# A change to a kernel

A Trainium2 kernel in raw Bass. Each change is traced through the code before it is run; then its result is given, and at the end why.

## The inputs

From the reference program:

~~~python
kernel_name = 'mk_xattn_ffn_d1_seqx_r4_c7e211'
~~~

The reference program's inputs, by name, type and shape:

~~~text
x: float32 [4, 512, 1024]
ctx_4096: float32 [4, 64, 1024]
L0_xattn_Wq: float32 [1536, 1024]
L0_xattn_Wk: float32 [384, 1024]
L0_xattn_Wv: float32 [384, 1024]
L0_xattn_Wo: float32 [1024, 1536]
L0_ffn_w_gate: float32 [2752, 1024]
L0_ffn_w_up: float32 [2752, 1024]
L0_ffn_w_down: float32 [1024, 2752]
~~~

## The kernel

This version passes the check below. Parts that the changes do not touch are left out, as marked.

~~~python
from contextlib import ExitStack
import concourse.bass as bass
from concourse import mybir
ALU = mybir.AluOpType
ACT = mybir.ActivationFunctionType
F32 = mybir.dt.float32
F16 = mybir.dt.float16
BF16 = mybir.dt.bfloat16
AX = mybir.AxisListType
P = 128
B = 4
T = 512
C = 64
S = T + C
D = 1024
KD = D // P
HD = 96
KV = 4
G = 4
H = KV * G
TT = T // P
ST = TT + 1
QC = 3
# ... lines 24 to 26 left out
AREA = 186368
# ... lines 28 to 30 left out
EV = 16
I = 2752
QI = I // B
GU = 11
GU_LAST = 2 * QI - (GU - 1) * P
DN = 2
# ... lines 37 to 40 left out
MAGIC = 1.5 * 2.0 ** 23
TILES = B * TT
NUNIT = GU + DN
def unit_shape(n):
    return (P if n < GU - 1 else GU_LAST, D) if n < GU else (P, I)
# ... lines 46 to 51 left out
CUT = 11 * P
HALF = QC * D // 2
# ... lines 54 to 61 stand in the diff
def out_units(kv):
    return [("WO", kv, t, h) for h in range(2) for t in range(TT)]
# ... lines 64 to 69 stand in the diff
    if b == B:
        side = labelled(b - 1, (SCALES + o[2][2:6], o[2][6:] + o[3])[j])
        if j == 0:
            return [], values, side
        gates = [("G", n) for n in range(FIRST_GATES)]
        return side[:1] + gates[:-1], values, side[1:2] + gates[-1:] + side[2:]
    if b == 0:
        before, first = {}, {0: LATE_KEYS, 1: q[1][:1], 2: q[1][1:2], 3: q[1][2:], 4: q[2][:1], 5: q[2][1:2],
# ... lines 78 to 84 stand in the diff
                12: o[1][6:] + q[0][:1], 13: q[0][1:2] + k[:2], 14: q[0][2:] + k[2:4], 15: k[4:] + o[2][:3]}
    else:
        then = {7: o[0][:4], 8: q[3][:1] + o[0][4:5], 9: o[0][5:] + q[3][1:2], 10: q[3][2:] + o[1][:1], 11: o[1][1:4],
                12: o[1][4:6], 13: o[1][6:], 14: o[2][:1], 15: o[2][1:2]}
    side = labelled(b - 1, before.get(j, [])) + labelled(b, first.get(j, []) + then.get(j, []))
# ... lines 90 to 126 left out
OUT_USES = [(b, kv, h) for b in range(B) for kv in range(KV) for h in range(2)]
# ... lines 128 to 146 left out
NG_UNITS = B * NUNIT
def halves_of(u):
    return 1 if u < GU else 2
def weight_units():
    g, units = 0, []
    for b in range(B):
        first, last = WEIGHTS_IN[b]
        for i in range(UNITS[b]):
            part = first + (last - first) * (i + 0.4) / UNITS[b]
# ... lines 156 to 158 left out
def split_items():
# ... lines 160 to 164 left out
    items += [(used(0, ("WO", kv, 0, h)) - 12, ("o", kv, h)) for kv in range(KV) for h in range(2)]
    return items
def staged_items():
    items = sorted(weight_units() + split_items())
    return [(0.0, i) for i in (("wv", 0), ("wv", 1), ("q", 0, 1), ("q", 0, 2))] + items
# ... lines 170 to 186 stand in the diff
PIECES = 4
TOKEN_AT = (-36.0, -26.0, -11.0, -2.0)
TOKEN_HI = (-26.5, -16.5, 9.0, 11.5)
TOKEN_TURN = (0.3, 4.5, 16.0, 20.0)
def stage_events():
    act, dve, sp = [], [], []
    done, split, lifted, kept = {0: 0.0, 1: 0.0, 2: 0.0, 3: 0.0}, 0.0, 0.0, [0.0, 0.0]
    for n, (t, i) in enumerate(STAGE):
# ... lines 195 to 206 left out
        g, halves = i[1], item_halves(i)
# ... lines 208 to 225 left out
def token_events(b):
    q = filled_at(b, ("Q", KV - 1, QC - 1))
    act, dve, pool, sp = [], [], [], []
    for t in range(TT):
        s, hi = q + TOKEN_AT[t], q + TOKEN_HI[t]
        sp += [(s - 8.0, "tokens", b, t), (q + TOKEN_TURN[t], "turn_tokens", b, t)]
# ... lines 232 to 240 stand in the diff
    pool = []
    for o in (o for step in ORDER for o in step):
        t = END[o]
        if o[0] == "S":
# ... lines 245 to 292 left out
    for n, use in enumerate(QUERY_USES):
        if direct(use):
            sp.append((filled_at(*QUERY_USES[n - 2]) + 0.3, "query_w", n))
    for n, (b, kv, h) in enumerate(OUT_USES):
# ... lines 297 to 300 left out
    b, kv, h = OUT_USES[n]
    return b, ("WO", kv, TT - 1, h)
ACT_ORDER, DVE_ORDER, POOL_ORDER, SP_ORDER = engine_events()
def splits_before(n, slot):
    return sum(1 for i, use in enumerate(QUERY_USES[:n]) if not direct(use) and i % 2 == slot)
def loads_before(use):
    n = QUERY[use]
# ... lines 308 to 313 stand in the diff
    return (None, KEYS[2 * c + 1]) if c < 2 else (0, LATE_KEYS[-1])
class Area:
    def __init__(self, nc, ctx, size):
        self.nc = nc
        ctx.enter_context(nc.sbuf_tensor("area", [P, size // 4], F32))
        self.base, self.size = nc.sbuf_base - size, size
        self.end, self.at = 0, {}
    def place(self, name, shape, dt, start):
        size = WIDTH[dt]
        for n in shape[1:]:
            size *= n
        self.at[name], self.end = start, -(-(start + size) // 32) * 32
        assert self.end <= self.size, name
        return self.nc.alloc_sbuf_tensor_at(name, shape, dt, offset=self.base + start)
    def take(self, name, shape, dt):
        return self.place(name, shape, dt, self.end)
class Kept:
    def __init__(self, nc, ctx):
        def sb(name, shape, dt):
            return ctx.enter_context(nc.sbuf_tensor(name, shape, dt))
        def sem(name):
            return ctx.enter_context(nc.semaphore(name))
        self.ident = sb("ident", [P, P], F32)
        self.minus_half = sb("minus_half", [P, TT], F32)
        self.s_w = sb("s_w", [P, B * NUNIT], F32)
        self.s_row = sb("s_row", [B * NUNIT, P], F32)
        self.w_first = sb("w_first", [P, 4 * QC * D], BF16)
        self.area = Area(nc, ctx, AREA)
# ... lines 342 to 346 left out
        self.ctx_lo = sem("ctx_lo")
        self.g_done = sem("g_done")
        self.w_out = sem("w_out")
# ... lines 350 to 353 left out
        self.s_row_up = sem("s_row_up")
def attention_tensors(area):
# ... lines 356 to 368 stand in the diff
        ("p_nat", [P, NN, 2 * S], F16),
        ("pT", [P, 2, PB, T], F16),
        ("x_acc", [P, TT, D], F32),
        ("wo2", [P, 2, 2, HALF], F16),
# ... lines 373 to 378 left out
def attention_phase(nc, ctx, x, ctxT, wqT, wkT, wvT, woT, w_gu, w_dn, x2, wq_c, wo_c, gu_q, dn_q, kept,
                    tensors, ffn):
    def sem(name):
        return ctx.enter_context(nc.semaphore(name))
    ident, minus_half, s_w, s_row = kept.ident, kept.minus_half, kept.s_w, kept.s_row
    w_first, w_first_in, x2_out = kept.w_first, kept.w_first_in, kept.x2_out
    (xc, xh, xnT, wq2, w_in, w_int, w_t, v_hi, v_lo, q2, k2, p_f, p_nat, pT, x_acc, wo2, o2, o3, stats, small) = tensors
    xnT_hi, xnT_lo = xnT[:, 0:KD, :], xnT[:, KD:2 * KD, :]
# ... lines 387 to 393 stand in the diff
    w_amax, w_inv = small[:, 40:42], small[:, 42:43]
    ps_g, ps_s = kept.ps_g, kept.ps_s
    ps_o = ctx.enter_context(nc.psum_tensor("ps_o", [P, 512], F32))
    x_lo_s, ctx_lo, g_done, pv_done, acc_done = kept.x_lo_s, kept.ctx_lo, kept.g_done, kept.pv_done, kept.acc_done
    w_out, w_turned, w_stored, s_row_up = kept.w_out, kept.w_turned, kept.w_stored, kept.s_row_up
    consts = sem("consts")
    dconsts = sem("dconsts")
# ... lines 401 to 406 stand in the diff
    e_out = sem("e_out")
    h_up = sem("h_up")
# ... lines 409 to 431 left out
    ctx_hi = sem("ctx_hi")
    v_up = sem("v_up")
    v_done = sem("v_done")
# ... lines 435 to 438 left out
    def bank(use):
        return ps_g[AT[use] % NG]
    def filled(eng, use):
        eng.wait_ge(g_done, AT[use] + 1)
    def evacuated(eng, use):
        kind = use[1][0]
        if kind == "WO":
            eng.wait_ge(acc_done, ADDED[use] + 1)
        elif kind == "ST":
            eng.wait_ge(s_row_up, 1)
        elif kind == "V":
            eng.wait_ge(v_done, VALUE[use] + 1)
        else:
            eng.wait_ge(ev_lo, SPLIT[use] + 1)
    def tile_no(b, t):
# ... lines 454 to 459 stand in the diff
        return xh[:, t % 2, :]
    def head(b, j):
# ... lines 462 to 467 left out
        kv, g = group_of(j)
# ... lines 469 to 471 left out
    def scores(t):
        return ps_s[t % 2][:, 0:S]
    def staged(eng, n):
        eng.wait_ge(w_in_s[n % 2], (n // 2 + 1) * EV)
# ... lines 476 to 482 stand in the diff
        kind, *a = STAGE[n][1]
        if kind == "wv":
            cols = slice(a[0] * HALF, (a[0] + 1) * HALF)
            return wv_hi[:, cols], wv_lo[:, cols]
        if kind == "q":
# ... lines 488 to 503 stand in the diff
    def queries_ready(eng, b, kv, g):
        src = None if b == 0 and kv == 0 else (b - 1 if kv == 0 else b)
        if g == G - 1:
            eng.wait_ge(q_moved, (head(b, 0) // G + kv + 1) * QC * EV)
        else:
            evacuated(eng, (src, ("Q", kv, g)))
    def sync(sp):
        def stage(n):
            if n >= 2:
# ... lines 513 to 519 stand in the diff
            elif kind == "wv":
                rows, cols, src = P, HALF, wvT[:, a[0] * HALF:(a[0] + 1) * HALF]
            elif kind == "q":
# ... lines 523 to 529 stand in the diff
            if kind == "q":
                slot = (a[0] * QC + a[1]) % 2
# ... lines 532 to 542 left out
        def out_w(n):
            _, kv, h = OUT_USES[n]
            filled(sp, out_done(n - 2))
            sp.wait_ge(wo_kept[h], KV * EV)
# ... lines 547 to 553 stand in the diff
            sp.dma_start(dst.rearrange("(p m) e -> p (m e)", m=4), w_t[:, at:at + width]).then_inc(w_stored[k % 2], EV)
        def tokens(b, t):
# ... lines 556 to 562 stand in the diff
            sp.wait_ge(x_lo_s, tile_no(b, t) + 1)
            if b is not None and t == 0:
# ... lines 565 to 574 stand in the diff
            sp.dma_start(x_acc[:], x[b * T:(b + 1) * T, :].rearrange("(t p) d -> p t d", p=P)).then_inc(acc_in, EV)
        def turn_p(b, j, t):
# ... lines 577 to 581 left out
        def move_q(b, kv):
            evacuated(sp, (b, ("Q", kv, QC - 1)))
            for c in range(QC):
                sp.dma_start(q2[32 * c:32 * c + 32, kv % 2, :, G - 1, :], q2[HD:P, kv % 2, :, c, :]).then_inc(
                    q_moved, EV)
        def move_k(b):
# ... lines 588 to 590 left out
            for c in range(QC):
                sp.dma_start(k2[32 * c:32 * c + 32, :, G - 1, :], k2[HD:P, :, c, :]).then_inc(k_moved, EV)
        def move_o(b, kv):
            sp.wait_ge(o_lo_s, head(b, kv * G + HEADS.index(G - 1)) + 1)
            for c in range(QC):
                sp.dma_start(o2[HD:P, kv % 2, :, c, :], o3[32 * c:32 * c + 32, :, :]).then_inc(o_moved, EV)
        def store_x(b, h):
            sp.wait_ge(acc_done, ADDED[b, ("WO", KV - 1, TT - 1, h)] + 1)
            c = slice(h * 512, (h + 1) * 512)
            sp.dma_start(x2[b * T:(b + 1) * T, c].rearrange("(t p) d -> p t d", p=P), x_acc[:, :, c]).then_inc(
# ... lines 601 to 607 stand in the diff
            sp.dma_start(w_first[:, first * D:end * D].rearrange("p (n e) -> p n e", e=D // 4),
                         gu_q[first:end].rearrange("u (i p) e -> p (u i) e", p=P)).then_inc(w_first_in, EV)
        run = {"stage": stage, "cache": cache, "query_w": query_w, "out_w": out_w, "keep": keep,
               "tokens": tokens, "turn_tokens": turn_tokens, "context": context, "residual": residual,
               "turn_p": turn_p, "move_q": move_q, "move_k": move_k,
               "move_o": move_o, "store_x": store_x, "first_gates": first_gates, **ffn["sync"](sp)}
# ... lines 614 to 619 stand in the diff
        tokens(None, 3)
        sp.dma_start(early_wq, wqT[0, :, 0:D]).then_inc(e_in[0], EV)
# ... lines 622 to 634 left out
    def gpsimd(pool):
# ... lines 636 to 644 left out
        def tokens_lo(b, t, h):
            lo, x, hi = [a[:, o + h * 512:o + (h + 1) * 512] for a, o in
                         ((halves(b, t), D), (token_tile(b, t), 0), (halves(b, t), 0))]
            if h == 0:
                pool.wait_ge(x_hi_s, tile_no(b, t) + 1)
# ... lines 650 to 659 stand in the diff
            pool.wait_ge(inv_done, tile(b, j, t) + 1)
            nc.gpsimd.tensor_scalar(f, f, inv_sum[:, j % 2, t:t + 1], P_UP, ALU.mult, ALU.mult).then_inc(p_scaled, 1)
        def chances_lo(b, j, t):
            f, h = p_f[:, tile(b, j, t) % NF, :], p_nat[:, t % NN, :]
            pool.wait_ge(p_high, tile(b, j, t) + 1)
            nc.gpsimd.tensor_tensor(h[:, S + C:2 * S], f[:, 0:T], h[:, 0:T], ALU.subtract)
            nc.gpsimd.tensor_tensor(h[:, S:S + C], f[:, T:S], h[:, T:S], ALU.subtract).then_inc(p_low, 1)
        run = {"power": power, "tokens_lo": tokens_lo, "context_lo": context_lo, "scaled": chances_scaled, "low": chances_lo,
               **ffn["gpsimd"](pool)}
# ... lines 669 to 674 stand in the diff
            run[what](*a)
    def tensor(pe):
# ... lines 677 to 679 left out
        def three(o, pairs, first, last):
            for i, (l_hi, l_lo, r_hi, r_lo) in enumerate(pairs):
                nc.tensor.matmul(o, l_hi, r_hi, start=(first and i == 0), stop=False)
                nc.tensor.matmul(o, l_hi, r_lo, start=False, stop=False)
                mm = nc.tensor.matmul(o, l_lo, r_hi, start=False, stop=(last and i == len(pairs) - 1))
            if last:
                mm.then_inc(g_done, 1)
        def chunks(part, n):
            return range(part * KD // n, (part + 1) * KD // n)
        def k_proj(use, part, n):
            b, (_, q, h, *_) = use
            if part == 0:
# ... lines 692 to 698 stand in the diff
            ws = [(c, slice(c * QC * P + q * P, c * QC * P + (q + 1) * P)) for c in chunks(part, n)]
            three(o, [(wk_hi[:, w], wk_lo[:, w], xnT_hi[:, c, s], xnT_lo[:, c, s]) for c, w in ws],
                  part == 0, part == n - 1)
        def v_proj(use, part, n):
            b, (_, s) = use
# ... lines 704 to 717 stand in the diff
        def q_proj(use, part, n):
            b, (_, kv, q) = use
            slot = (kv * QC + q) % 2
            if part == 0:
# ... lines 722 to 727 left out
                if kv == 0 and q == 0:
                    for t in range(TT):
                        pe.wait_ge(xn_turned[t], EV if b is None else b * EV + 2 * EV)
# ... lines 731 to 735 left out
        def out_proj(use, part, n):
            b, (_, kv, t, h) = use
            if t == 0 and h == 0:
                pe.wait_ge(o_lo_s, head(b, (kv + 1) * G))
                pe.wait_ge(o_moved, (b * KV + kv + 1) * QC * EV)
            if t == 0:
                if b:
                    pe.wait_ge(wo_in[h], ((b - 1) * KV + kv + 1) * EV)
# ... lines 744 to 750 left out
        def turn_scales(use, part, n):
            pe.wait_ge(w_small, smalls(B * NUNIT, 0))
            claim(use)
            nc.tensor.transpose(bank(use)[0:B * NUNIT, 0:P], s_w[:], ident[:]).then_inc(g_done, 1)
        def score_tile(b, j, t):
            kv, g = group_of(j)
            if t == 0:
                queries_ready(pe, b, kv, g)
                if kv == G - 1:
                    pe.wait_ge(k_moved, (b + 1) * QC * EV)
# ... lines 761 to 767 left out
            for i, (l, hl) in enumerate(((qh, 0), (qh, 1), (ql, 0))):
                nc.tensor.matmul(o[:, 0:T], l, k2[0:HD, hl, kv, 0:T], start=(i == 0), stop=(i == 2))
                mm = nc.tensor.matmul(o[:, T:S], l, k2[0:HD, hl, kv, T:S], start=(i == 0), stop=(i == 2))
            mm.then_inc(s_done, 1)
        def pv_tile(b, j, t):
            kv = j // G
            if t == 0:
                if j == 0:
                    evacuated(pe, values_use(b))
                if head(b, j):
                    pe.wait_ge(o_lo_s, head(b, j))
                for i in range(TT):
# ... lines 780 to 787 stand in the diff
                mm.then_inc(pv_done, 1)
        unit = {"K": k_proj, "V": v_proj, "Q": q_proj, "WO": out_proj, "ST": turn_scales}
        pe.wait_ge(consts, 3)
        pe.wait_ge(dconsts, 3)
# ... lines 792 to 795 left out
        for step in ORDER:
            for kind, b, *a in step:
# ... lines 798 to 805 left out
                else:
                    u, part = a
                    unit[u[0]]((b, u), part, parts(u))
    def scalar(act):
        DOWN = 1.0 / W_UP
        def w_split(n):
# ... lines 812 to 821 left out
            nc.scalar.activation(split_to(n)[0], split_from(n), ACT.Copy, scale=W_UP).then_inc(h_up, 1)
        def early_split(i):
            act.wait_ge(e_in[i], EV)
            hi, src = ((wq2[:, 0, 0, :], early_wq), (wk_hi, early_wk))[i]
            nc.scalar.activation(hi, src, ACT.Copy, scale=W_UP).then_inc(e_up, 1)
        def lift(g, h):
# ... lines 828 to 834 stand in the diff
            filled(act, use)
            if u[0] == "ST":
                nc.scalar.activation(s_row[:], bank(use)[0:B * NUNIT, 0:P], ACT.Copy).then_inc(s_row_up, 1)
            elif u[0] == "Q":
                nc.scalar.activation(q2[:, u[1] % 2, 0, u[2], :], bank(use)[:], ACT.Copy,
                                     scale=DOWN * SCALE).then_inc(ev_hi, 1)
            elif u[0] == "K":
                _, c, h, *_ = u
                nc.scalar.activation(k2[:, 0, c, h * (S // 2):(h + 1) * (S // 2)], bank(use)[:, 0:S // 2], ACT.Copy,
# ... lines 844 to 855 stand in the diff
            if n >= NF:
# ... lines 857 to 859 left out
        def chances_hi(b, j, t):
# ... lines 861 to 866 left out
            nc.scalar.activation(p_nat[:, t % NN, 0:S], p_f[:, tile(b, j, t) % NF, :], ACT.Copy).then_inc(p_high, 1)
        def out_hi(b, j):
# ... lines 869 to 872 left out
            if g == G - 1 and head(b, j) >= G:
                act.wait_ge(o_moved, (head(b, j) // G) * QC * EV)
            nc.scalar.activation(out_rows(j)[0], ps_o[0:HD, :], ACT.Copy, scale=1.0 / P_UP).then_inc(o_hi_s, 1)
        def tokens_hi(b, t):
            act.wait_ge(ln_y, tile_no(b, t) + 1)
# ... lines 878 to 893 stand in the diff
        tokens_hi(None, 2)
        tokens_hi(None, 3)
        evac(None, PRO[0])
# ... lines 897 to 907 left out
    def vector(dve):
        DOWN = 1.0 / W_UP
        def w_split(n):
            hi, lo = split_to(n)
            dve.wait_ge(h_up, split_no(n))
            nc.vector.scalar_tensor_tensor(lo, split_from(n), W_UP, hi, ALU.mult, ALU.subtract).then_inc(h_out, 1)
        def early_split(i):
            dve.wait_ge(e_up, i + 1)
            hi, lo, src = ((wq2[:, 0, 0, :], wq2[:, 0, 1, :], early_wq), (wk_hi, wk_lo, early_wk))[i]
            nc.vector.scalar_tensor_tensor(lo, src, W_UP, hi, ALU.mult, ALU.subtract).then_inc(e_out, 1)
        def norm_stats(b, t):
            first = tile_no(b, t) * 4
            dve.wait_ge(x_in[t], EV if b is None else b * EV + 2 * EV)
            for h in range(2):
                nc.vector.bn_stats(stats[:, h, :], token_tile(b, t)[:, h * 512:(h + 1) * 512]).then_inc(ln_st, 1)
            dve.wait_ge(ln_st, first + 2)
            dve.nop(nofuse=True)
            nc.vector.bn_aggr(mean_var[:, t, :], stats[:]).then_inc(ln_st, 1)
            dve.wait_ge(ln_st, first + 3)
            nc.vector.tensor_scalar(var_eps[:, t:t + 1], mean_var[:, t, 1:2], EPS, None, ALU.add).then_inc(ln_st, 1)
        def norm_tokens(b, t):
            dve.wait_ge(ln_pow, tile_no(b, t) + 1)
            nc.vector.tensor_scalar(token_tile(b, t), token_tile(b, t), mean_var[:, t, 0:1], rstd[:, t:t + 1],
                                    ALU.subtract, ALU.mult).then_inc(ln_y, 1)
        def evac(b, u):
# ... lines 933 to 943 stand in the diff
                _, kv, q = u
                nc.vector.scalar_tensor_tensor(q2[:, kv % 2, 1, q, :], bank(use)[:], DOWN * SCALE,
                                               q2[:, kv % 2, 0, q, :], ALU.mult, ALU.subtract).then_inc(ev_lo, 1)
            else:
                _, c, h, *_ = u
                s = slice(h * (S // 2), (h + 1) * (S // 2))
                nc.vector.scalar_tensor_tensor(k2[:, 1, c, s], bank(use)[:, 0:S // 2], DOWN, k2[:, 0, c, s],
                                               ALU.mult, ALU.subtract).then_inc(ev_lo, 1)
# ... lines 952 to 958 left out
        def out_lo(b, j):
            hi, lo = out_rows(j)
            dve.wait_ge(o_hi_s, head(b, j) + 1)
            nc.vector.scalar_tensor_tensor(lo, ps_o[0:HD, :], 1.0 / P_UP, hi, ALU.mult, ALU.subtract).then_inc(
                o_lo_s, 1)
# ... lines 964 to 976 stand in the diff
            dve.wait_ge(w_small, smalls(g, halves))
            if halves == 2:
                nc.vector.tensor_tensor(w_amax[0:rows, 0:1], w_amax[0:rows, 0:1], w_amax[0:rows, 1:2],
                                        ALU.max).then_inc(w_small, 1)
                dve.wait_ge(w_small, smalls(g, 3))
            nc.vector.tensor_scalar(s, w_amax[0:rows, 0:1], 1.0 / QMAX, S_MIN, ALU.mult, ALU.max).then_inc(w_small, 1)
            dve.wait_ge(w_small, smalls(g + 1, -1))
            nc.vector.reciprocal(w_inv[0:rows, :], s).then_inc(w_small, 1)
        def round_off(g, h):
            n = ITEM["w", g]
# ... lines 987 to 993 stand in the diff
            rows, _ = unit_part(g, h)
            at, width = turned_to(k)
            dve.wait_ge(w_out, k + 1)
# ... lines 997 to 999 left out
            nc.vector.transpose(w_t[0:rows, at:at + width].rearrange("p (m k c) -> p m k c", m=4, c=32),
                                w_int[0:rows, 0:width].rearrange("p (k c m) -> p m k c", c=32, m=4)).then_inc(w_turned, 1)
        def add_out(b, u):
            use = (b, u)
            _, kv, t, h = u
# ... lines 1005 to 1009 left out
            xs = x_acc[:, t, h * 512:(h + 1) * 512]
            nc.vector.scalar_tensor_tensor(xs, bank(use)[:], 1.0 / (W_UP * W_UP), xs, ALU.mult,
                                           ALU.add).then_inc(acc_done, 1)
# ... lines 1013 to 1019 stand in the diff
        run["begin"]()
# ... lines 1021 to 1043 left out
def ffn_phase(nc, ctx, x2, s_d, gu_q, dn_q, kept, out):
    NR = 4
# ... lines 1046 to 1051 left out
    def sem(name):
        return ctx.enter_context(nc.semaphore(name))
    place, at = kept.area.place, kept.area.at
    w_first, w_first_in, minus_half = kept.w_first, kept.w_first_in, kept.minus_half
    w_gu0 = w_first[:, 0:GU * D].rearrange("p (n e) -> p n e", n=4 * GU)
    x_ln = place("x_ln", [P, D], F32, at["xc"])
    x_int = place("x_int", [P, D], BF16, kept.area.end)
# ... lines 1059 to 1066 stand in the diff
    g_sb = place("g_sb", [P, 2, 512], F32, kept.area.end)
    u_sb = place("u_sb", [P, 2, 512], F32, kept.area.end)
    h_sb = place("h_sb", [P, I], F32, kept.area.end)
# ... lines 1070 to 1076 stand in the diff
    rstd = sb("rstd2", [P, 1], F32)
    x_max = sb("x_max", [P, 1], F32)
# ... lines 1079 to 1117 left out
    def sync_steps(sp):
        def ln_tile(t):
# ... lines 1120 to 1126 stand in the diff
            if isinstance(t, int) and t == 0:
                sp.wait_ge(kept.pv_done, B * H)
# ... lines 1129 to 1131 left out
        def x_transpose(t):
            sp.wait_ge(x_q, t + 2)
            first = isinstance(t, int) and t < 2
            if not first:
                sp.wait_ge(gu_done, t * NUSE)
            elif t == 1:
                sp.wait_ge(kept.pv_done, B * H)
            sp.nop(nofuse=True)
# ... lines 1140 to 1146 stand in the diff
            if q == 3:
                sp.wait_ge(kept.w_turned, turned)
                sp.wait_ge(kept.pv_done, B * H)
            for parity in range(2):
                sp.wait_ge(kept.w_stored[parity], stores_before(turned, parity) * EV)
            first, end = i * GU // PIECES, (i + 1) * GU // PIECES
            sp.dma_start(w_gu[:, ((q - 1) * GU + first) * 4:((q - 1) * GU + end) * 4, :],
                         gu_q[q * GU + first:q * GU + end].rearrange("u (i p) e -> p (u i) e", p=P)).then_inc(gu_in[q], EV)
# ... lines 1155 to 1157 left out
        def scales_in():
# ... lines 1159 to 1161 left out
            for q in range(B):
                sp.dma_start(s_gu[:, q * GU:(q + 1) * GU, :], rows[q, 0:GU, :].partition_broadcast(P)).then_inc(
                    s_gu_in[q], EV)
            for q in range(B):
                sp.dma_start(s_dn[:, q * DN * P:(q + 1) * DN * P].rearrange("p (u c) -> p u c", u=DN),
                             rows[q, GU:NUNIT, :].partition_broadcast(P)).then_inc(s_dn_in[q], EV)
        return {"ln_tile": ln_tile, "res_tile": res_tile, "x_transpose": x_transpose, "load_gates": load_gates,
                "scales_out": scales_out, "scales_in": scales_in}
    def sync(sp):
# ... lines 1171 to 1180 left out
        def load_down(q):
            c, n = q % 2, B * DN // 2
            first = q // 2 * n
            sp.dma_start(w_dn[:, c, first * 4:(first + n) * 4, :],
                         dn_q[c, first:first + n].rearrange("u (i p) e -> p (u i) e", p=P)).then_inc(dn_in[q], EV)
# ... lines 1186 to 1211 left out
    def gate_group(pe, t, n, x):
# ... lines 1213 to 1216 left out
        for k in range(KD):
            mm = nc.tensor.matmul(ps_gu[n % NR][:, 0:nb * 32], x[:, k, :], w[:, n0:n0 + nb, k * 32:(k + 1) * 32],
                                  start=(k == 0), stop=(k == KD - 1))
        mm.then_inc(gu_done, 1)
# ... lines 1221 to 1229 left out
    def tensor(pe):
        first_gate = tensor_steps(pe)
        def gates(t):
# ... lines 1233 to 1235 left out
        def down(t, first=False):
            pe.wait_ge(h_turned, t * EV + EV)
            for h in range(2):
                pe.wait_ge(d_read, t * 2 + (h + 1))
                for c in range(IC):
# ... lines 1241 to 1243 left out
                    mm = nc.tensor.matmul(ps_d[h][:], hT[0:rows, c, :],
                                          w_dn[0:rows, c // KC, 16 * h:16 * h + 16, c % KC * 32:(c % KC + 1) * 32],
                                          start=(c == 0), stop=(c == IC - 1))
                mm.then_inc(d_done, 1)
# ... lines 1248 to 1256 left out
    def scalar(act):
# ... lines 1258 to 1262 left out
        def gates(t):
# ... lines 1264 to 1269 left out
    def vector_steps(dve):
        def x_stats(t):
            s = t * NX
            dve.wait_ge(ln_in, t * EV + EV)
            for h in range(2):
                nc.vector.bn_stats(stats[:, h, :], x_ln[:, h * 512:(h + 1) * 512]).then_inc(x_small, 1)
            dve.wait_ge(x_small, s + 2)
            dve.nop(nofuse=True)
            nc.vector.bn_aggr(mean_var[:], stats[:]).then_inc(x_small, 1)
            dve.wait_ge(x_small, s + 3)
            nc.vector.tensor_scalar(var_eps[:], mean_var[:, 1:2], EPS, None, ALU.add).then_inc(x_small, 1)
        def x_norm(t):
# ... lines 1282 to 1286 left out
            nc.vector.tensor_reduce(x_max[:], x_ln[:], AX.X, ALU.max, apply_absolute_value=True).then_inc(x_small, 1)
# ... lines 1288 to 1291 left out
        def x_quant(t, turned=None):
# ... lines 1293 to 1307 left out
    def vector(dve):
# ... lines 1309 to 1338 left out
        def gates(t, nxt=None, turned=None, first=False):
# ... lines 1340 to 1354 left out
        def h_part(t, turned=None):
# ... lines 1356 to 1386 left out
        gates(0, first=True)
# ... lines 1388 to 1406 left out
def kernel_program(nc, x, ctxT, wqT, wkT, wvT, woT, w_gu, w_dn, out):
# ... lines 1408 to 1413 left out
    with ExitStack() as ctx:
        kept = Kept(nc, ctx)
# ... lines 1416 to 1419 left out
        with nc.Block() as block:
            @block.sync
            def _(sp):
# ... lines 1423 to 1425 left out
            def _(pool):
# ... lines 1427 to 1429 left out
            def _(pe):
# ... lines 1431 to 1433 left out
            def _(act):
# ... lines 1435 to 1437 left out
            def _(dve):
                attention[4](dve)
                ffn[4](dve)
def kernel(**inputs):
# ... lines 1442 to 1448 left out
    rows = [[kv * G * HD + (c * HD + i if i < HD else 3 * HD + 32 * c + i - HD) for c in range(QC) for i in range(P)]
            for kv in range(KV)]
# ... lines 1451 to 1459 left out
    gate, up, down = f("L0_ffn_w_gate"), f("L0_ffn_w_up"), f("L0_ffn_w_down")
    part = lambda w, q, a, e: w[q * QI + a:q * QI + e]
# ... lines 1462 to 1470 left out
~~~

## The check

Each version is built for the chip and then run in the instruction-level simulator with its race detector on. The run must end, and the outputs must be finite and agree with the reference within bounds. A version can fail by a data race, a semaphore race, a deadlock, NaN or inf, wrong values, a read of memory that it has not written, or a refusal by the build. The simulator fills memory that was never written with NaN and refuses most reads of bytes that still belong to an earlier tile.

## Change 1, to the kernel above

~~~diff
--- before.py
+++ after.py
@@ -54,8 +54,9 @@
 UNITS = (5, 17, 17, 13)
 WEIGHTS_IN = ((0.45, 1.0), (0.0, 1.0), (0.0, 1.0), (0.0, 0.75))
 KEYS = [("K", c, h) for c in range(QC) for h in range(2)]
-VALUES = [("V", ST - 1)] + [("V", s) for s in range(TT)]
-PRO = VALUES + [("Q", 0, 0), ("Q", 0, 1)] + KEYS[:2] + [("Q", 0, 2)] + KEYS[2:4]
+VALUES = [("V", s) for s in range(TT)]
+PAIR = ("V", TT)
+PRO = [PAIR] + VALUES + [("Q", 0, 0), ("Q", 0, 1)] + KEYS[:2] + [("Q", 0, 2)] + KEYS[2:4]
 SCALES = [("ST",)]
 FIRST_GATES = 4
 LATE_KEYS = [(*u, 0) for u in KEYS[4:]]
@@ -64,6 +65,7 @@
 def side_work(s):
     b, j = divmod(s, H)
     q = [[("Q", kv, c) for c in range(QC)] for kv in range(KV)]
+    pair = [PAIR] if b % 2 == 0 else []
     o = [out_units(kv) for kv in range(KV)]
     v, k = VALUES, KEYS
     values = [("PV", *divmod(s - 2, H), t) for t in range(ST)] if 2 <= s < B * H + 2 else []
@@ -78,7 +80,7 @@
                              6: q[2][2:] + o[0][:1]}
     else:
         before = {0: o[2][3:6], 1: o[2][6:], 3: o[3][:1], 4: o[3][1:4], 5: o[3][4:]}
-        first = {0: q[1][:1], 1: v[:2], 2: v[2:], 3: q[1][1:], 4: q[2][:1], 6: q[2][1:]}
+        first = {0: q[1][:1], 1: pair + v[:2 - len(pair)], 2: v[2 - len(pair):], 3: q[1][1:], 4: q[2][:1], 6: q[2][1:]}
     if b < B - 1:
         a = 1 if b == 0 else 0
         then = {7: o[0][a:5], 8: q[3][:1] + o[0][5:6] + q[3][1:2], 9: o[0][6:] + q[3][2:], 10: o[1][:3], 11: o[1][3:6],
@@ -170,17 +172,30 @@
 STAGE = staged_items()
 ITEM = {i: n for n, (_, i) in enumerate(STAGE)}
 FIRST = 4
+def weight_table():
+    at = [n for n, (_, i) in enumerate(STAGE) if i[0] == "w"]
+    table = []
+    for q in range(B):
+        down = [k for k in range(NUNIT) if at[q * NUNIT + k] % 2 == 0][-DN:]
+        gates, downs = iter(range(GU)), iter(range(GU, NUNIT))
+        table += [(q, next(downs if k in down else gates)) for k in range(NUNIT)]
+    return table
+UNIT = weight_table()
+def halves_at(g):
+    return halves_of(UNIT[g][1])
 def item_halves(i):
-    return halves_of(i[1] % NUNIT) if i[0] == "w" else 1
+    return halves_at(i[1]) if i[0] == "w" else 1
 def lifts(g, half=0):
-    return sum(halves_of(i % NUNIT) for i in range(g)) + half + 1
+    return sum(halves_at(i) for i in range(g)) + half + 1
 def split_no(n):
     return sum(1 for _, i in STAGE[:n + 1] if i[0] != "w")
 def smalls(g, k):
-    return sum(2 * halves_of(i % NUNIT) + 1 for i in range(g)) + k
-TURNS = [(g, h) for g in range(NG_UNITS) for h in range(halves_of(g % NUNIT))]
+    return sum(2 * halves_at(i) + 1 for i in range(g)) + k
+TURNS = [(g, h) for g in range(NG_UNITS) for h in range(halves_at(g))]
 def wide(k):
-    return halves_of(TURNS[k][0] % NUNIT) == 2
+    return halves_at(TURNS[k][0]) == 2
+def gates_turned(q):
+    return TURNS.index((UNIT.index((q, GU - 1)), 0)) + 1
 def stores_before(k, parity):
     return (k - parity + 1) // 2
 LAND, LATE, KEPT, TURN = 6.0, 5.0, 8.0, 6.0
@@ -232,9 +247,10 @@
         dve += [(s, "stats", b, t), (s + 8.0, "norm", b, t)]
         pool += [(s + 2.5, "power", b, t), (hi + 2.5, "tokens_lo", b, t, 0), (hi + 4.5, "tokens_lo", b, t, 1)]
         act.append((hi, "tokens_hi", b, t))
-    sp.append((q + 15.0, "context", b))
-    act.append((q + 24.0, "context_hi", b))
-    pool.append((q + 25.5, "context_lo", b))
+    for i in range(2 if b % 2 else 1):
+        sp.append((q + 15.0 + 9.0 * i, "context", b, i))
+        act.append((q + 24.0 + 9.0 * i, "context_hi", b, i))
+        pool.append((q + 25.5 + 9.0 * i, "context_lo", b, i))
     return act, dve, pool, sp
 def engine_events():
     act, dve, sp = stage_events()
@@ -308,6 +324,10 @@
     return sum(1 for i, u in enumerate(QUERY_USES[:n]) if direct(u) and i % 2 == n % 2)
 def values_use(b):
     return (None if b == 0 else b), VALUES[-1]
+def pair_use(b):
+    return (None if b < 2 else 2), PAIR
+def contexts(b, i=0):
+    return b + 1 + b // 2 + i + 2 if b is not None else i + 1
 def keys_use(b, c):
     if b:
         return b - 1, KEYS[2 * c + 1]
@@ -356,13 +376,13 @@
     shapes = (
         ("xc", [P, 2, D], F32),
         ("xh", [P, 2, 2 * D], F16),
-        ("xnT", [P, 2 * KD, S], F16),
+        ("xnT", [P, 2 * KD, S + C], F16),
         ("wq2", [P, 2, 2, D], F16),
-        ("w_in", [P, 2, I], F32),
+        ("w_in", [P, I + HALF], F32),
         ("w_int", [P, CUT], BF16),
         ("w_t", [P, 2 * D], BF16),
-        ("v_hi", [P, ST, KV, HD], F16),
-        ("v_lo", [P, ST, KV, HD], F16),
+        ("v_hi", [P, ST + 1, KV, HD], F16),
+        ("v_lo", [P, ST + 1, KV, HD], F16),
         ("q2", [P, 2, 2, G, T], F16),
         ("k2", [P, 2, KV, S], F16),
         ("p_f", [P, NF, S], F32),
@@ -387,7 +407,7 @@
     wk_hi, wk_lo, wv_hi, wv_lo = [w_first[:, i * 3072:(i + 1) * 3072].bitcast(F16) for i in range(4)]
     early = pT[:].rearrange("p j m t -> p (j m t)").bitcast(F32)
     early_wk, early_wq = early[:, 0:3072], early[:, 3072:3072 + D]
-    ctx_in = xc[:, 0, 0:KD * C].rearrange("p (k c) -> p k c", k=KD)
+    ctx_in, ctx_in2 = [xc[:, i, 0:KD * C].rearrange("p (k c) -> p k c", k=KD) for i in range(2)]
     mean_var = small[:, 0:8].rearrange("p (t c) -> p t c", t=TT)
     var_eps, rstd = small[:, 8:12], small[:, 12:16]
     sums, inv_sum, neg_max = [small[:, a:a + 8].rearrange("p (j t) -> p j t", j=2) for a in (16, 24, 32)]
@@ -401,6 +421,7 @@
     x_in = [sem(f"x_in{t}") for t in range(TT)]
     acc_in = sem("acc_in")
     ctx_in_s = sem("ctx_in_s")
+    ctx_in2_s = sem("ctx_in2_s")
     w_in_s = [sem(f"w_in_s{i}") for i in range(2)]
     e_in = [sem(f"e_in{i}") for i in range(2)]
     e_up = sem("e_up")
@@ -454,6 +475,8 @@
         return t if b is None else (b + 1) * TT + t
     def token_tile(b, t):
         return x_acc[:, t, :] if b is None else xc[:, t % 2, :]
+    def context_tile(b, i):
+        return ctx_in2 if b is None and i else ctx_in
     def halves(b, t):
         if b is None and t >= 2:
             return p_nat[:].rearrange("p n s -> p (n s)")[:, (t - 2) * 2 * D:(t - 1) * 2 * D]
@@ -476,7 +499,7 @@
     def freed(eng, n):
         kind, *a = STAGE[n][1]
         if kind == "w":
-            eng.wait_ge(w_out, lifts(a[0], halves_of(a[0] % NUNIT) - 1))
+            eng.wait_ge(w_out, lifts(a[0], halves_at(a[0]) - 1))
         else:
             eng.wait_ge(h_out, split_no(n))
     def split_to(n):
@@ -488,16 +511,18 @@
             slot = (a[0] * QC + a[1]) % 2
             return wq2[:, slot, 0, :], wq2[:, slot, 1, :]
         return wo2[:, a[1], 0, :], wo2[:, a[1], 1, :]
+    def slot_of(n):
+        return w_in[:, I:] if n % 2 else w_in[:, 0:I]
     def split_from(n):
-        return w_in[:, n % 2, 0:split_to(n)[0].shape[-1]]
+        return slot_of(n)[:, 0:split_to(n)[0].shape[-1]]
     def use_of(n):
         kind, *a = STAGE[n][1]
         if kind == "q":
             return (None if a[0] == 0 else 0), ("Q", *a)
         return 0, ("WO", a[0], 0, a[1])
     def unit_part(g, h):
-        rows, cols = unit_shape(g % NUNIT)
-        return rows, slice(h * CUT, min((h + 1) * CUT, cols)) if g % NUNIT >= GU else slice(0, cols)
+        rows, cols = unit_shape(UNIT[g][1])
+        return rows, slice(h * CUT, min((h + 1) * CUT, cols)) if halves_at(g) == 2 else slice(0, cols)
     def turned_to(k):
         g, h = TURNS[k]
         return (0, CUT) if wide(k) else ((k % 2) * D, D)
@@ -513,7 +538,7 @@
                 freed(sp, n - 2)
             kind, *a = STAGE[n][1]
             if kind == "w":
-                q, u = divmod(a[0], NUNIT)
+                q, u = UNIT[a[0]]
                 rows, cols = unit_shape(u)
                 src = (w_gu[q * 2 * QI + u * P:q * 2 * QI + u * P + rows, :] if u < GU
                        else w_dn[q * DN * P + (u - GU) * P:q * DN * P + (u - GU + 1) * P, :])
@@ -523,7 +548,7 @@
                 rows, cols, src = P, D, wqT[a[0], :, a[1] * D:(a[1] + 1) * D]
             else:
                 rows, cols, src = P, HALF, woT[a[0], :, a[1] * HALF:(a[1] + 1) * HALF]
-            sp.dma_start(w_in[0:rows, n % 2, 0:cols], src).then_inc(w_in_s[n % 2], EV)
+            sp.dma_start(slot_of(n)[0:rows, 0:cols], src).then_inc(w_in_s[n % 2], EV)
         def cache(n):
             kind, *a = STAGE[n][1]
             freed(sp, n)
@@ -547,7 +572,7 @@
             sp.dma_start(wo2[:, h, :, :], wo_c[kv, h]).then_inc(wo_in[h], EV)
         def keep(k):
             g, h = TURNS[k]
-            q, u = divmod(g, NUNIT)
+            q, u = UNIT[g]
             at, width = turned_to(k)
             dst = gu_q[q * GU + u] if u < GU else dn_q[h, q * DN + (u - GU)]
             sp.wait_ge(w_turned, k + 1)
@@ -556,7 +581,7 @@
             if b is not None:
                 sp.wait_ge(x_lo_s, tile_no(b, t) - 1)
                 if t == 0:
-                    sp.wait_ge(ctx_lo, b + 1)
+                    sp.wait_ge(ctx_lo, contexts(b) - 1)
             row = t * P if b is None else (b + 1) * T + t * P
             sp.dma_start(token_tile(b, t), x[row:row + P, :]).then_inc(x_in[t], EV)
         def turn_tokens(b, t):
@@ -565,10 +590,12 @@
                 filled(sp, (b, ("Q", KV - 1, QC - 1)))
             sp.nop(nofuse=True)
             sp.dma_start_transpose(xnT[:, :, t * P:(t + 1) * P], halves(b, t)).then_inc(xn_turned[t], EV)
-        def context(b):
+        def context(b, i=0):
             if b is not None:
                 sp.wait_ge(x_lo_s, tile_no(b, 2) + 1)
-            sp.dma_start(ctx_in, ctxT[0 if b is None else b + 1]).then_inc(ctx_in_s, EV)
+                sp.wait_ge(ctx_lo, contexts(b, i) - 1)
+            sp.dma_start(context_tile(b, i), ctxT[(0 if b is None else b + 1) + i]).then_inc(
+                ctx_in2_s if b is None and i else ctx_in_s, EV)
         def residual(b):
             sp.wait_ge(x2_out, b * 2 * EV)
             sp.wait_ge(x_lo_s, TT)
@@ -601,7 +628,7 @@
                 x2_out, EV)
         def first_gates(i):
             filled(sp, values_use(B - 1))
-            turned = TURNS.index((GU - 1, 0)) + 1
+            turned = gates_turned(0)
             for parity in range(2):
                 sp.wait_ge(w_stored[parity], stores_before(turned, parity) * EV)
             first, end = i * GU // PIECES, (i + 1) * GU // PIECES
@@ -614,6 +641,7 @@
         tokens(None, 0)
         context(None)
         stage(0)
+        context(None, 1)
         tokens(None, 1)
         stage(1)
         tokens(None, 2)
@@ -650,10 +678,10 @@
             ins = nc.gpsimd.tensor_tensor(lo, x, hi, ALU.subtract)
             if h:
                 ins.then_inc(x_lo_s, 1)
-        def context_lo(b):
-            n = 1 if b is None else b + 2
-            pool.wait_ge(ctx_hi, n)
-            nc.gpsimd.tensor_tensor(xnT_lo[:, :, T:S], ctx_in, xnT_hi[:, :, T:S], ALU.subtract).then_inc(
+        def context_lo(b, i=0):
+            cols = slice(T + i * C, S + i * C)
+            pool.wait_ge(ctx_hi, contexts(b, i))
+            nc.gpsimd.tensor_tensor(xnT_lo[:, :, cols], context_tile(b, i), xnT_hi[:, :, cols], ALU.subtract).then_inc(
                 ctx_lo, 1)
         def chances_scaled(b, j, t):
             f = p_f[:, tile(b, j, t) % NF, :]
@@ -669,6 +697,8 @@
         context_lo(None)
         for t in range(TT):
             power(None, t)
+            if t == 0:
+                context_lo(None, 1)
             tokens_lo(None, t, 0)
             tokens_lo(None, t, 1)
         for _, what, *a in POOL_ORDER:
@@ -692,7 +722,7 @@
                 if q == 0 and h == 0:
                     pe.wait_ge(e_out, 2)
                 if q == 0 and h == 1:
-                    pe.wait_ge(ctx_lo, 1 if b is None else b + 2)
+                    pe.wait_ge(ctx_lo, contexts(b))
                 claim(use)
             o = bank(use)[:, 0:S // 2]
             s = slice(h * (S // 2), (h + 1) * (S // 2))
@@ -704,14 +734,15 @@
             if b is None:
                 if part == 0 and s < TT:
                     pe.wait_ge(xn_turned[s], EV)
-                elif s == ST - 1:
-                    pe.wait_ge(ctx_lo, 1)
+                elif s == TT:
+                    pe.wait_ge(ctx_lo, contexts(None, 1))
                     freed(pe, ITEM["wv", part])
+            elif part == 0 and s == TT:
+                pe.wait_ge(ctx_lo, contexts(b - 1, 1))
             if part == 0:
                 claim(use)
-            rows = P if s < TT else C
-            o = bank(use)[0:rows, 0:KV * HD]
-            t = slice(s * P, s * P + rows)
+            o = bank(use)[:, 0:KV * HD]
+            t = slice(s * P, s * P + P)
             ws = [(c, slice(c * KV * HD, (c + 1) * KV * HD)) for c in chunks(part, n)]
             three(o, [(xnT_hi[:, c, t], xnT_lo[:, c, t], wv_hi[:, w], wv_lo[:, w]) for c, w in ws],
                   part == 0, part == n - 1)
@@ -780,8 +811,9 @@
                     pe.wait_ge(p_turned[i], (head(b, j) + 1) * EV)
             o = ps_o[0:HD, :]
             p = pT[:, j % 2, :, :]
-            nc.tensor.matmul(o, v_lo[:, t, kv, :], p[:, t, :], start=(t == 0), stop=False)
-            mm = nc.tensor.matmul(o, v_hi[:, t, kv, :], p[:, t, :], start=False, stop=(t == TT))
+            row = t if t < TT else TT + b % 2
+            nc.tensor.matmul(o, v_lo[:, row, kv, :], p[:, t, :], start=(t == 0), stop=False)
+            mm = nc.tensor.matmul(o, v_hi[:, row, kv, :], p[:, t, :], start=False, stop=(t == TT))
             if t < TT:
                 nc.tensor.matmul(o, v_hi[:, t, kv, :], p[:, ST + t, :], start=False, stop=False)
             else:
@@ -828,7 +860,7 @@
             n = ITEM["w", g]
             rows, cols = unit_part(g, h)
             act.wait_ge(w_small, smalls(g + 1, 0))
-            w = w_in[0:rows, n % 2, cols]
+            w = slot_of(n)[0:rows, cols]
             nc.scalar.activation(w, w, ACT.Copy, bias=MAGIC, scale=w_inv[0:rows, :]).then_inc(w_up, 1)
         def evac(b, u):
             use = (b, u)
@@ -844,12 +876,14 @@
                                      scale=DOWN).then_inc(ev_hi, 1)
             else:
                 s = u[1]
-                rows = P if s < TT else C
-                src = bank(use)[0:rows, 0:KV * HD].rearrange("p (k d) -> p k d", k=KV)
-                ins = nc.scalar.activation(v_hi[0:rows, s, :, :], src, ACT.Copy)
-                if s == TT:
-                    ins = nc.scalar.activation(v_hi[rows:2 * rows, s, :, :], src, ACT.Copy)
-                ins.then_inc(v_up, 1)
+                src = bank(use)[:, 0:KV * HD].rearrange("p (k d) -> p k d", k=KV)
+                if s < TT:
+                    nc.scalar.activation(v_hi[:, s, :, :], src, ACT.Copy).then_inc(v_up, 1)
+                else:
+                    for i in range(2):
+                        for rows in (slice(0, C), slice(C, P)):
+                            ins = nc.scalar.activation(v_hi[rows, TT + i, :, :], src[i * C:i * C + C], ACT.Copy)
+                    ins.then_inc(v_up, 1)
         def chances(b, j, t):
             n = tile(b, j, t)
             act.wait_ge(mx_done, n + 1)
@@ -878,16 +912,21 @@
             if b is not None:
                 act.wait_ge(xn_turned[(t - 2) % TT], b * EV + (2 * EV if t >= 2 else EV))
             nc.scalar.activation(halves(b, t)[:, 0:D], token_tile(b, t), ACT.Copy).then_inc(x_hi_s, 1)
-        def context_hi(b):
-            act.wait_ge(ctx_in_s, EV if b is None else (b + 2) * EV)
+        def context_hi(b, i=0):
+            if b is None and i:
+                act.wait_ge(ctx_in2_s, EV)
+            else:
+                act.wait_ge(ctx_in_s, (contexts(b, i) - (b is not None)) * EV)
             if b is not None:
-                filled(act, values_use(b))
-            nc.scalar.activation(xnT_hi[:, :, T:S], ctx_in, ACT.Copy).then_inc(ctx_hi, 1)
+                filled(act, keys_use(b, QC - 1))
+                filled(act, pair_use(b))
+            nc.scalar.activation(xnT_hi[:, :, T + i * C:S + i * C], context_tile(b, i), ACT.Copy).then_inc(ctx_hi, 1)
         run = {"split": w_split, "lift": lift, "evac": evac, "exp": chances, "high": chances_hi, "out_hi": out_hi,
                "tokens_hi": tokens_hi, "context_hi": context_hi}
         act.wait_ge(dconsts, 3)
         context_hi(None)
         w_split(0)
+        context_hi(None, 1)
         tokens_hi(None, 0)
         w_split(1)
         tokens_hi(None, 1)
@@ -933,11 +972,15 @@
             use = (b, u)
             if u[0] == "V":
                 s = u[1]
-                rows = P if s < TT else C
+                src = bank(use)[:, 0:KV * HD].rearrange("p (k d) -> p k d", k=KV)
                 dve.wait_ge(v_up, VALUE[use] + 1)
-                nc.vector.tensor_tensor(v_lo[0:rows, s, :, :],
-                                        bank(use)[0:rows, 0:KV * HD].rearrange("p (k d) -> p k d", k=KV),
-                                        v_hi[0:rows, s, :, :], ALU.subtract).then_inc(v_done, 1)
+                if s < TT:
+                    ins = nc.vector.tensor_tensor(v_lo[:, s, :, :], src, v_hi[:, s, :, :], ALU.subtract)
+                else:
+                    for i, rows in enumerate((slice(0, C), slice(C, P))):
+                        ins = nc.vector.tensor_tensor(v_lo[0:C, TT + i, :, :], src[rows], v_hi[rows, TT + i, :, :],
+                                                      ALU.subtract)
+                ins.then_inc(v_done, 1)
                 return
             dve.wait_ge(ev_hi, SPLIT[use] + 1)
             if u[0] == "Q":
@@ -964,13 +1007,14 @@
         def tile_scale(g, h):
             n = ITEM["w", g]
             rows, cols = unit_part(g, h)
-            halves = halves_of(g % NUNIT)
-            s = s_w[0:rows, g:g + 1]
+            halves = halves_at(g)
+            q, u = UNIT[g]
+            s = s_w[0:rows, q * NUNIT + u:q * NUNIT + u + 1]
             if h == 0:
                 staged(dve, n)
                 if g:
                     dve.wait_ge(w_up, lifts(g) - 1)
-            nc.vector.tensor_reduce(w_amax[0:rows, h:h + 1], w_in[0:rows, n % 2, cols], AX.X, ALU.max,
+            nc.vector.tensor_reduce(w_amax[0:rows, h:h + 1], slot_of(n)[0:rows, cols], AX.X, ALU.max,
                                     apply_absolute_value=True).then_inc(w_small, 1)
             if h < halves - 1:
                 return
@@ -987,7 +1031,7 @@
             rows, cols = unit_part(g, h)
             dve.wait_ge(w_up, lifts(g, h))
             dve.wait_ge(w_turned, TURNS.index((g, h)))
-            nc.vector.tensor_scalar(w_int[0:rows, 0:cols.stop - cols.start], w_in[0:rows, n % 2, cols], MAGIC, None,
+            nc.vector.tensor_scalar(w_int[0:rows, 0:cols.stop - cols.start], slot_of(n)[0:rows, cols], MAGIC, None,
                                     ALU.subtract).then_inc(w_out, 1)
         def turn(g, h):
             k = TURNS.index((g, h))
@@ -1013,7 +1057,7 @@
         run = {"split": w_split, "stats": norm_stats, "norm": norm_tokens, "evac": evac, "max": row_max,
                "invert": invert, "out_lo": out_lo, "scale": tile_scale, "round": round_off, "turn": turn, "add": add_out,
                **ffn["vector"](dve)}
-        nc.vector.memset(v_lo[C:P, TT, :, :], 0.0).then_inc(dconsts, 1)
+        nc.vector.memset(v_lo[C:P, TT:, :, :], 0.0).then_inc(dconsts, 1)
         nc.vector.memset(w_int[:].bitcast(F32), 0.0).then_inc(dconsts, 1)
         nc.vector.memset(w_t[:].bitcast(F32), 0.0).then_inc(dconsts, 1)
         nc.vector.memset(s_w[:], 1.0)
@@ -1059,8 +1103,8 @@
     xT0 = place("xT0", [P, KD, P], BF16, kept.area.end)
     assert kept.area.end <= at["xh"]
     w_gu = place("w_gu_sb", [P, (B - 1) * GU * 4, KD * 32], BF16, at["xh"])
-    assert kept.area.end <= at["v_lo"]
-    s_gu = place("s_gu", [P, B * GU, P], F32, at["v_lo"])
+    assert kept.area.end <= at["q2"]
+    s_gu = place("s_gu", [P, B * GU, P], F32, kept.area.end)
     s_dn = place("s_dn", [P, D], F32, kept.area.end)
     x_res = place("x_res", [P, D], F32, kept.area.end)
     xT = place("xT", [P, KD, P], BF16, kept.area.end)
@@ -1070,7 +1114,7 @@
     h_int = place("h_int", [P, IC * P], BF16, kept.area.end)
     hT = place("hT", [P, IC, P], BF16, kept.area.end)
     w_dn = place("w_dn_sb", [P, 2, B * DN * 4, CUT // 4], BF16, kept.area.end)
-    assert at["w_dn_sb"] <= at["x_acc"] and kept.area.end <= at["stats"]
+    assert at["w_dn_sb"] <= at["x_acc"] and kept.area.end <= AREA
     stats = sb("stats2", [P, 2, 6], F32)
     mean_var = sb("mean_var2", [P, 2], F32)
     var_eps = sb("var_eps2", [P, 1], F32)
@@ -1120,7 +1164,7 @@
             if isinstance(t, int) and t == 0:
                 sp.wait_ge(kept.x2_out, EV * 2)
                 sp.wait_ge(kept.x_lo_s, B * TT)
-                sp.wait_ge(kept.ctx_lo, B)
+                sp.wait_ge(kept.ctx_lo, contexts(B - 2))
             sp.wait_ge(x_q, t + 1)
             sp.dma_start(x_ln[:], x2[bass.ds(t * P, P), :]).then_inc(ln_in, EV)
         def res_tile(t):
@@ -1140,7 +1184,7 @@
             sp.dma_start_transpose((xT0 if first and t == 0 else xT)[:], x_int[:]).then_inc(x_turned, EV)
         def load_gates(q, i):
             sp.wait_ge(kept.g_done, AT[B - 1, ("Q", KV - 1, QC - 1)] + 1)
-            turned = TURNS.index((q * NUNIT + GU - 1, 0)) + 1
+            turned = gates_turned(q)
             if q >= 2:
                 turned = len(TURNS)
                 sp.wait_ge(kept.w_out, turned)
~~~

### Trace

1. Hunks in order.
- VALUES loses the context row tile; PAIR = ("V", TT) heads PRO, and `side_work` adds it at b=2.
- `weight_table`/UNIT renumber weight items; `halves_at` replaces `halves_of(g % NUNIT)`; `gates_turned` is new.
- `token_events` gains a second context when b is odd; `pair_use` and `contexts` are new.
- xnT widens to S + C, w_in becomes I + HALF columns, v_hi/v_lo get row ST.
- `ctx_in2` and semaphore `ctx_in2_s` are new; waits on ctx_lo are renumbered.
- SP, Pool, PE, ACT and DVE steps follow; the v_lo memset covers `TT:`.
- FFN placement: s_gu moves to `kept.area.end`, and the end assert is against AREA.

2. Do the ctx_lo counts agree with the increments? `contexts` parses as `(b + 1 + b // 2 + i + 2) if b is not None else (i + 1)`. Prologue gives 1 and 2. b=0 gives 3; b=1 gives 4 and 5; b=2 gives 6. The Pool increments once per `context_lo`: 2 + 1 + 2 + 1 = 6. The FFN wait `contexts(B - 2)` is 6, so the last one is met exactly.

3. ctx_in_s: the DMA (None, 1) goes to ctx_in2_s, so b=0 waits (3-1)*16 = 32, its second DMA; b=1 waits 48 and 64; b=2 waits 80. Each later DMA waits `contexts(b, i) - 1` on ctx_lo, so only one is in flight and no partial sum of two DMAs can meet a wait, the danger the Trainium skill's DMA page describes for a shared semaphore.

4. Staging bytes. ctx_in2 is xc[:, 1, 0:512]. Prologue tokens use x_acc, so xc is not theirs. The first xc[:, 1] writer is tokens(0, 1), issued after tokens(0, 0), which waits ctx_lo >= 2: both prologue contexts have been read by then. For b=1, i=1, context(1, 1) overwrites ctx_in only at ctx_lo >= 4, after ACT and Pool have read context 2. tokens(2, 0) waits 5. Ordered.

5. xnT columns. PAIR multiplies xnT columns 512:640, 128 stationary columns. In the prologue PE waits ctx_lo >= 2, so both 64-column parts are written. For (2, PAIR) it waits `contexts(1, 1)` = 5, so batches 2 and 3 are in. Keys for use b wait `contexts(b)`: 3, 4, 6, the T:S columns of the right batch.

6. Can context_hi overwrite columns still being read? It waits `keys_use(b, QC - 1)` and `pair_use(b)`. b=0: late keys and (None, PAIR). b=1: (0, KEYS[5]) and (None, PAIR). b=2: (1, KEYS[5]) and (2, PAIR), the reader of the pair that batch 3's reload would destroy. Token V tiles read only 0:512. Closed by those two `filled` lines.

7. Evacuation of PAIR. Bank rows 0:64 are the even batch, 64:128 the odd one. ACT writes v_hi[0:64] and v_hi[64:128] of row TT+i from `src[i * C:i * C + C]`: four copies, v_up on the last. The Trainium skill gives ScalarE a strict FIFO. DVE then takes src[rows] minus v_hi[rows, TT+i], both at start partition 0 or both at 64, into v_lo[0:64]. One input is PSUM and the other SBUF, so neither the two-PSUM-input limit nor the two-SBUF-quadrant hang applies. v_lo[64:128] of both rows stays zero by the memset `v_lo[C:P, TT:, :, :]`.

8. PV reads `TT + b % 2`. Batches 0 and 1 use the prologue pair, 2 and 3 the pair computed at b=2. `evacuated(pe, values_use(b))` names ("V", 3), issued after PAIR, so PAIR is evacuated earlier on the same DVE queue. Batch 3's row is written at b=2 and not rewritten.

9. Does the rewrite of v at b=2, j=1 meet PV of (1, 15), also in that step? evac has only `filled(act, use)`, so PE order must place PV first. The old list put two V units there, V(4) first; b=2 now puts PAIR and V(0) in the same two places. b=1 puts V(0), V(1) there, and at j=2 two units instead of three before PV(1, 0). The builder of ORDER is left out, so this interleave cannot be confirmed from the lines; the printed lists keep V at the same steps.

10. The weight table. Each quarter has 13 items, and the last two at even stage index become downs 11 and 12. Slot 0 is w_in[:, 0:2752], slot 1 has 1536 columns. Downs need 2752 and land only in even n. Gates and queries need 1024, wv and wo 1536, so every odd item fits. Lifts, smalls and TURNS all count through `halves_at`, so totals remain 60 turns.

11. Are scales and stores matched with units? tile_scale writes column q*13+u and keep uses `q, u = UNIT[g]`, so the FFN's rows[q, u] finds them. `gates_turned(q)` is the turn of gate 10, the last gate handed out in the quarter, so all its gates precede it. Downs may now sit between gates; w_t for a wide turn covers 0:1408, both narrow halves. The waits in `turn` are left out, but narrow-to-wide and wide-to-narrow neighbours existed already at quarter boundaries.

12. Space. xnT grows 2048, v_hi and v_lo 768 each, w_in shrinks 4864: net -1280 bytes. Offsets: xh 8192, xnT 16384, wq2 36864, w_in 45056, w_int 62208, w_t 65024, v_hi 69120, v_lo 73728, q2 78336. w_gu ends at 8192 + 67584 = 75776, which passes `<= at["q2"]`. It now covers 2048 bytes of v_lo in the q=3 part, and that load waits `pv_done, B * H`. The q=2 part (30720 to 53248) covers xnT's tail, wq2 and w_in; it waits the last Q and all of w_out. Closed.

13. FFN end: s_gu starts at 75776, the same address as before, so later FFN tensors keep theirs and the attention tensors slide 1280 below. The relaxed assert lets w_dn reach stats and small. Is that a race? That tail belongs to the last down load, which also covers output buffers and x_acc bytes; stats and small feed work upstream of the final acc_done. Its waits are left out, yet any wait that frees x_acc after its store follows the last DVE add, behind the earlier DVE work on stats and w_amax. No fault is shown.

14. Deadlock over context(1, 1)? SP, at q+24, waits Pool's context_lo(1, 0) at q+25.5, which needs ACT at q+24 and the DMA issued at q+15. That chain does not need a later SP item directly. Prologue: SP issues both contexts before tokens(None, 1), and ACT takes the second after w_split(0), whose stage(0) is issued earlier. No cycle appears.

15. Weighing: counts, operands and slots close. The riskiest new access is the reload of xnT columns T:S for batch 3 after the pair at b=2, closed by `filled(act, pair_use(b))`. What is left open is the unseen interleave in ORDER and the unseen down-load waits. The forecast is a pass.

Verdict before the run: it passes the check (chance of passing: 77 in 100).

### Result

The version passed the check.

## Why change 1 passed

A near version failed with a semaphore race:

~~~text
SemaphoreRace: Activation (I-10590) waits for semaphore $154 ctx_in_s >= 16, which can be met by SP (I-87) (incremented it to 16) and also by SP (I-89) (incremented it to 32): on hardware the wait may pass after either.
~~~

From that version to this one:

~~~diff
--- before.py
+++ after.py
@@ -422,4 +422,5 @@
     acc_in = sem("acc_in")
     ctx_in_s = sem("ctx_in_s")
+    ctx_in2_s = sem("ctx_in2_s")
     w_in_s = [sem(f"w_in_s{i}") for i in range(2)]
     e_in = [sem(f"e_in{i}") for i in range(2)]
@@ -594,5 +595,6 @@
                 sp.wait_ge(x_lo_s, tile_no(b, 2) + 1)
                 sp.wait_ge(ctx_lo, contexts(b, i) - 1)
-            sp.dma_start(context_tile(b, i), ctxT[(0 if b is None else b + 1) + i]).then_inc(ctx_in_s, EV)
+            sp.dma_start(context_tile(b, i), ctxT[(0 if b is None else b + 1) + i]).then_inc(
+                ctx_in2_s if b is None and i else ctx_in_s, EV)
         def residual(b):
             sp.wait_ge(x2_out, b * 2 * EV)
@@ -912,5 +914,8 @@
             nc.scalar.activation(halves(b, t)[:, 0:D], token_tile(b, t), ACT.Copy).then_inc(x_hi_s, 1)
         def context_hi(b, i=0):
-            act.wait_ge(ctx_in_s, contexts(b, i) * EV)
+            if b is None and i:
+                act.wait_ge(ctx_in2_s, EV)
+            else:
+                act.wait_ge(ctx_in_s, (contexts(b, i) - (b is not None)) * EV)
             if b is not None:
                 filled(act, keys_use(b, QC - 1))
~~~

The place most easily broken is the prologue, which now loads two contexts back to back: `context(None)`, `stage(0)`, `context(None, 1)`. Nothing makes SP wait between the two loads, because the `ctx_lo` wait stands under `if b is not None`.

In the near version both loads ended in `.then_inc(ctx_in_s, EV)`, and ACT waited for `contexts(b, i) * EV`, which is 16 for the first context. The message says that `ctx_in_s >= 16` can be met by SP I-87 or by SP I-89. The message does not print the calls, but with `EV = 16` the counts 16 and 32 are the first two increments of `ctx_in_s`, and the first two loads that SP issues on it are the two prologue loads.

The rule behind the message, for two DMAs in flight on one semaphore: an increment that a wait does not count must be ordered after the wait or after the increments that it counts. The Trainium skill's DMA page gives the reason: two DMAs in flight on one semaphore can fill a count before the first has landed, so ACT could have copied stale context.

The passing version sends the second load to `ctx_in2_s if b is None and i else ctx_in_s`, and ACT waits on `ctx_in2_s` for it. Since `ctx_in_s` then misses one increment, the later waits subtract it: `(contexts(b, i) - (b is not None)) * EV` gives 32, 48, 64 and 80.

Every later load on `ctx_in_s` first waits for `ctx_lo` to reach `contexts(b, i) - 1`, that is 2, 3, 4 and 5, so the context before it has already been consumed.

The trace in hindsight. The forecast was right. Step 3 decided it: it saw that the second prologue load has its own semaphore, recounted 32, 48, 64 and 80 correctly, and named the shared-semaphore danger. Step 15 ranked another access as riskiest, the reload of xnT for batch 3.

Step 11 is false in "narrow-to-wide and wide-to-narrow neighbours existed already at quarter boundaries": before the change narrow-to-wide stood inside each quarter, from unit 10 to unit 11, and only wide-to-narrow stood at the boundary.

Step 13 is false in saying that the last down load also covers "x_acc bytes": the last quarter of `w_dn_sb` starts at 139008 + 33792 = 172800, while `x_acc` lies before the 12288 bytes of `wo2` in an area that now ends at or below 185088, so `x_acc` ends at or below 172800. The argument from x_acc bytes in that last load therefore does not hold.

Steps 9, 11 and 13 rested on left-out lines: ORDER, the waits in `turn`, and the waits before the down loads. The pass settles these doubts for the simulator; a run on a chip is not run.

To carry over. When a change adds a second DMA that can be in flight beside an earlier one on the same semaphore, check that the wait for the first cannot be met by the second. If the new one gets its own semaphore, recount every later wait on the old one.
